# Four fused transformer layers of cross-attention and feed-forward blocks

A Trainium2 kernel in Tile, and a series of changes to it. Each change is traced through the code, then its result is given.

The kernel keeps 2048 tokens in SBUF as four groups `K.x[g]` of four 128-row tiles and runs eight attention and feed-forward blocks in place on them. TensorE does the products and transposes into PSUM, from a `wide` tag of three slots and a `narrow` tag of two. VectorE and ScalarE evacuate PSUM and do the norms, softmaxes and activations, and GpSimd takes some SBUF-only elementwise work. Four blocks run on generators (three functions, since the L2 and L3 attention share `heads_tile`) that `interleave` steps round by round: each round starts at most one new unit, then advances every running unit to its next `yield`. Tile derives all semaphores from the reads and writes, and a tile waits at its first write until an earlier tile of its tag gives up a slot.

## The inputs

The reference program's inputs, by name, type and shape:

~~~text
x: float32 [32, 64, 128]
ctx_1024: float32 [32, 64, 128]
L0_xattn_ln1_g: float32 [128]
L0_xattn_ln1_b: float32 [128]
L0_xattn_ln2_g: float32 [128]
L0_xattn_ln2_b: float32 [128]
L0_xattn_Wq: float32 [128, 1024]
L0_xattn_Wkv: float32 [128, 2048]
L0_xattn_Wo: float32 [1024, 128]
L0_ffn_ln_gamma: float32 [128]
L0_ffn_ln_beta: float32 [128]
L0_ffn_fc1_q: int32 [128, 512]
L0_ffn_fc1_scales: float32 [1, 512]
L0_ffn_fc1_bias: float32 [512]
L0_ffn_fc2_q: int32 [512, 128]
L0_ffn_fc2_scales: float32 [4, 128]
L0_ffn_fc2_bias: float32 [128]
L1_xattn_Wq: float32 [128, 128]
L1_xattn_bq: float32 [128]
L1_xattn_Wk: float32 [128, 128]
L1_xattn_bk: float32 [128]
L1_xattn_Wv: float32 [128, 128]
L1_xattn_bv: float32 [128]
L1_xattn_Wo: float32 [128, 128]
L1_xattn_bo: float32 [128]
L1_ffn_w_r1: float32 [128, 32]
L1_ffn_b_r1: float32 [32]
L1_ffn_w_r2: float32 [32, 8]
L1_ffn_b_r2: float32 [8]
L1_ffn_w_h1: float32 [128, 32]
L1_ffn_b_h1: float32 [32]
L1_ffn_w_h2: float32 [32, 1]
L1_ffn_b_h2: float32 [1]
L1_ffn_expert_w1: float32 [8, 256, 64]
L1_ffn_expert_b1: float32 [8, 64]
L1_ffn_expert_w2: float32 [8, 64, 384]
L1_ffn_expert_b2: float32 [8, 384]
L1_ffn_w_s1: float32 [256, 64]
L1_ffn_b_s1: float32 [64]
L1_ffn_w_s2: float32 [64, 384]
L1_ffn_b_s2: float32 [384]
L1_ffn_shared_weight: float32 []
L1_ffn_w_f1: float32 [128, 256]
L1_ffn_b_f1: float32 [256]
L1_ffn_w_f2: float32 [256, 128]
L1_ffn_b_f2: float32 [128]
L1_ffn_integration_weight: float32 [128]
L1_ffn_mu: float32 [128]
L2_xattn_Wq: float32 [128, 128]
L2_xattn_bq: float32 [128]
L2_xattn_Wk: float32 [128, 128]
L2_xattn_bk: float32 [128]
L2_xattn_Wv: float32 [128, 128]
L2_xattn_bv: float32 [128]
L2_xattn_Wo: float32 [128, 128]
L2_xattn_bo: float32 [128]
L2_ffn_W_in: float32 [128, 512]
L2_ffn_b_in: float32 [512]
L2_ffn_W_out: float32 [512, 128]
L2_ffn_b_out: float32 [128]
L3_xattn_Wq: float32 [128, 128]
L3_xattn_bq: float32 [128]
L3_xattn_Wk: float32 [128, 128]
L3_xattn_bk: float32 [128]
L3_xattn_Wv: float32 [128, 128]
L3_xattn_bv: float32 [128]
L3_xattn_Wo: float32 [128, 128]
L3_xattn_bo: float32 [128]
L3_ffn_gate_w: float32 [8, 128]
L3_ffn_weight: float32 [8, 128, 128]
~~~

## The kernel

This version passes the check below.

~~~python
import math
from contextlib import ExitStack
from types import SimpleNamespace
import numpy as np
import concourse.bass as bass
import concourse.tile as tile
from concourse import bass_isa, mybir
from concourse._compat import with_exitstack
from concourse.masks import make_identity
F32 = mybir.dt.float32
I32 = mybir.dt.int32
AF = mybir.ActivationFunctionType
ALU = mybir.AluOpType
AX = mybir.AxisListType
P = 128
NT = 16
NG = 4
GT = 4
GN = GT * P
UT = 2
UN = UT * P
S = 64
EPS = 1e-5
NEG = -1.0e30
ROUND = 12582912.0
DT = 0.1
NE = 9
COLS = [
    ("L0_xattn_ln1_g", 1), ("L0_xattn_ln1_b", 1), ("L0_xattn_ln2_g", 1), ("L0_xattn_ln2_b", 1),
    ("L0_ffn_ln_gamma", 1), ("L0_ffn_ln_beta", 1), ("L0_ffn_fc1_bias", 4), ("L0_ffn_fc2_bias", 1),
    ("L1_xattn_bq", 1), ("L1_xattn_bk", 1), ("L1_xattn_bv", 1), ("L1_xattn_bo", 1),
    ("L1_ffn_b_r1", 1), ("L1_ffn_b_r2", 1), ("L1_ffn_b_h1", 1), ("L1_ffn_w_h2", 1), ("L1_ffn_b_h2", 1),
    ("L1_ffn_expert_b1", 4), ("L1_ffn_b_s1", 1), ("L1_ffn_expert_b2", 24), ("L1_ffn_b_s2", 3),
    ("L1_ffn_shared_weight", 1), ("L1_ffn_b_f1", 2), ("L1_ffn_b_f2", 1),
    ("L1_ffn_integration_weight", 1), ("L1_ffn_mu", 1),
    ("L2_xattn_bq", 1), ("L2_xattn_bk", 1), ("L2_xattn_bv", 1), ("L2_xattn_bo", 1),
    ("L2_ffn_b_in", 4), ("L2_ffn_b_out", 1),
    ("L3_xattn_bq", 1), ("L3_xattn_bk", 1), ("L3_xattn_bv", 1), ("L3_xattn_bo", 1),
]
COL_AT = {}
for _name, _n in COLS:
    COL_AT[_name] = sum(n for _, n in COLS[: len(COL_AT)])
NCOL = sum(n for _, n in COLS)
SINGLE = ("L1_ffn_b_h2", "L1_ffn_shared_weight")
def col(K, name, i=0):
    at = COL_AT[name] + i
    return K.cols[:, at : at + 1]
def wide(K, shape, name):
    return K.ps.tile(shape, F32, tag="wide", name=name, bufs=3)
def narrow(K, shape, name):
    return K.ps.tile(shape, F32, tag="narrow", name=name, bufs=2)
def interleave(units, depth=2):
    units = iter(units)
    running, more = [], True
    while running or more:
        if more and len(running) < depth:
            unit = next(units, None)
            if unit is None:
                more = False
            else:
                running.append(unit)
        running = [u for u in running if next(u, StopIteration) is not StopIteration]
def ln_stats(K, pool, xg):
    nc = K.nc
    n = xg.shape[1]
    st = pool.tile([P, n, 6], F32, name="ln_st")
    mv = pool.tile([P, n, 2], F32, name="ln_mv")
    for t in range(n):
        nc.vector.bn_stats(st[:, t, :], xg[:, t, :])
        nc.vector.bn_aggr(mv[:, t, :], st[:, t, :])
    rs = pool.tile([P, n], F32, name="ln_rs")
    nc.vector.tensor_scalar(rs, mv[:, :, 1], EPS, None, ALU.add)
    rstd = pool.tile([P, n], F32, name="ln_rstd")
    nc.gpsimd.tensor_tensor(rstd, rs, K.neghalf.to_broadcast([P, n]), ALU.pow)
    return mv, rstd
def ln_twice(K, pool, mv, rstd):
    nc = K.nc
    v2 = pool.tile([P, GT], F32, name="ln_v2")
    nc.vector.tensor_tensor(v2, mv[:, :, 1], rstd, ALU.mult)
    nc.vector.tensor_tensor(v2, v2, rstd, ALU.mult)
    nc.vector.tensor_scalar(v2, v2, EPS, None, ALU.add)
    r2 = pool.tile([P, GT], F32, name="ln_r2")
    nc.gpsimd.tensor_tensor(r2, v2, K.neghalf.to_broadcast([P, GT]), ALU.pow)
    nc.vector.tensor_tensor(r2, r2, rstd, ALU.mult)
    return r2
def ln_apply(K, out, xg, mv, rstd):
    for t in range(xg.shape[1]):
        K.nc.vector.tensor_scalar(
            out[:, t, :], xg[:, t, :], mv[:, t, 0:1], rstd[:, t : t + 1], ALU.subtract, ALU.mult
        )
def normed(K, pool, xg, name):
    mv, rstd = ln_stats(K, pool, xg)
    xn = pool.tile(list(xg.shape), F32, name=name)
    ln_apply(K, xn, xg, mv, rstd)
    return xn
def turned(K, src, name):
    ps = narrow(K, [P, src.shape[1] * P], name)
    for t in range(src.shape[1]):
        K.nc.tensor.transpose(ps[:, t * P : (t + 1) * P], src[:, t, :], K.ident)
    return ps
def softmax(K, pool, src, mask, n, k, name):
    nc = K.nc
    e = pool.tile([P, n, k], F32, name=f"{name}_e")
    if mask is not None:
        nc.vector.tensor_tensor(e, src, mask.unsqueeze(1).to_broadcast([P, n, k]), ALU.add)
        src = e
    nm = pool.tile([P, n], F32, name=f"{name}_nm")
    nc.vector.tensor_reduce(nm, src, AX.X, ALU.max, negate=True)
    nc.vector.tensor_tensor(e, src, nm.unsqueeze(2).to_broadcast([P, n, k]), ALU.add)
    nc.scalar.activation(e, e, AF.Exp)
    rs = pool.tile([P, n], F32, name=f"{name}_rs")
    nc.vector.tensor_reduce(rs, e, AX.X, ALU.add)
    nc.vector.reciprocal(rs, rs)
    return e, rs
def bias_row(K, pool, terms, name):
    nc = K.nc
    ps = narrow(K, [P, P], f"{name}_ps")
    for i, (vec, mat) in enumerate(terms):
        nc.tensor.matmul(
            ps, vec.to_broadcast([P, P]), mat, start=(i == 0), stop=(i == len(terms) - 1)
        )
    row = pool.tile([P, P], F32, name=name)
    nc.vector.tensor_copy(row, ps)
    return row
def top2(K, pool, lg, below, name):
    nc = K.nc
    n = lg.shape[1]
    full = [P, n, 8]
    hots, tops = [], []
    for i in range(2):
        m = pool.tile([P, n], F32, name=f"{name}_m{i}")
        nc.vector.tensor_reduce(m, lg, AX.X, ALU.max)
        s = pool.tile(full, F32, name=f"{name}_s{i}")
        nc.vector.tensor_tensor(s, lg, m.unsqueeze(2).to_broadcast(full), ALU.is_equal)
        nc.vector.tensor_tensor(s, s, K.rank.unsqueeze(1).to_broadcast(full), ALU.mult)
        ms = pool.tile([P, n], F32, name=f"{name}_ms{i}")
        nc.vector.tensor_reduce(ms, s, AX.X, ALU.max)
        hot = pool.tile(full, F32, name=f"{name}_hot{i}")
        nc.vector.tensor_tensor(hot, s, ms.unsqueeze(2).to_broadcast(full), ALU.is_equal)
        if i == 0:
            rest = pool.tile(full, F32, name=f"{name}_rest")
            nc.vector.scalar_tensor_tensor(rest, hot, below, lg, ALU.mult, ALU.add)
            lg = rest
        hots.append(hot)
        tops.append(m)
    return hots, tops
def constants(K, pool):
    nc = K.nc
    K.ident = pool.tile([P, P], F32, name="ident")
    make_identity(nc, K.ident)
    K.neghalf = pool.tile([P, 1], F32, name="neghalf")
    nc.vector.memset(K.neghalf, -0.5)
    K.pair_mask = pool.tile([P, P], F32, name="pair_mask")
    nc.vector.memset(K.pair_mask, NEG)
    for b in range(2):
        nc.vector.memset(K.pair_mask[b * S : (b + 1) * S, b * S : (b + 1) * S], 0.0)
    K.causal = pool.tile([P, S], F32, name="causal")
    K.outside = pool.tile([P, S], F32, name="outside")
    nc.gpsimd.memset(K.causal, 0.0)
    nc.gpsimd.memset(K.outside, 0.0)
    for b in range(2):
        half = slice(b * S, (b + 1) * S)
        nc.gpsimd.affine_select(
            out=K.causal[half, :], in_=K.causal[half, :], compare_op=ALU.is_ge, fill=NEG,
            base=0, pattern=[[-1, S]], channel_multiplier=1,
        )
        for sign in (1, -1):
            nc.gpsimd.affine_select(
                out=K.outside[half, :], in_=K.outside[half, :], compare_op=ALU.is_ge, fill=1.0,
                base=16, pattern=[[-sign, S]], channel_multiplier=sign,
            )
    K.head = pool.tile([P, 16], F32, name="head")
    nc.gpsimd.memset(K.head, 1.0)
    nc.gpsimd.affine_select(
        out=K.head, in_=K.head, compare_op=ALU.is_ge, fill=0.0,
        base=0, pattern=[[-8, 16]], channel_multiplier=1,
    )
    nc.gpsimd.affine_select(
        out=K.head, in_=K.head, compare_op=ALU.is_ge, fill=0.0,
        base=7, pattern=[[8, 16]], channel_multiplier=-1,
    )
    K.parity = pool.tile([P, P], F32, name="parity")
    nc.vector.memset(K.parity, 0.0)
    by_head = K.parity.rearrange("p (j r d) -> p j r d", r=2, d=8)
    for r in range(2):
        nc.vector.memset(by_head[r * S : (r + 1) * S, :, r, :], 1.0)
    K.rank = pool.tile([P, 8], F32, name="rank")
    for e in range(8):
        nc.vector.memset(K.rank[:, e : e + 1], float(8 - e))
def context(K):
    K.ctxT = []
    for g in range(NG):
        ps = turned(K, K.ctx[g], "ctx_ps")
        ct = K.const.tile([P, GN], F32, name=f"ctxT{g}")
        K.nc.scalar.copy(ct, ps)
        K.ctxT.append(ct)
def l0_xattn(K):
    with (
        K.tc.tile_pool(name="l0x_g", bufs=2, reuse_waits="tile") as gp,
        K.tc.tile_pool(name="l0x_t", bufs=2, reuse_waits="tile") as tp,
    ):
        interleave(l0_xattn_tile(K, gp, tp, g, t) for g in range(NG) for t in range(GT))
def l0_xattn_inputs(K, gp, g):
    nc = K.nc
    xg = K.x[g]
    kv = gp.tile([P, 2 * GT, 2 * S], F32, name="kv")
    cn = normed(K, gp, K.ctx[g], "cn")
    ps = turned(K, cn, "cn_ps")
    nc.vector.tensor_scalar(
        kv[:, :, 0:S], ps.rearrange("p (b s) -> p b s", s=S),
        col(K, "L0_xattn_ln1_g"), col(K, "L0_xattn_ln1_b"), ALU.mult, ALU.add,
    )
    mv, rstd = ln_stats(K, gp, xg)
    r12 = ln_twice(K, gp, mv, rstd)
    lat = gp.tile([P, GT, P], F32, name="lat")
    ln_apply(K, lat, xg, mv, r12)
    ps = turned(K, lat, "lat_ps")
    nc.vector.tensor_scalar(
        kv[:, :, S : 2 * S], ps.rearrange("p (b s) -> p b s", s=S),
        col(K, "L0_xattn_ln2_g"), col(K, "L0_xattn_ln2_b"), ALU.mult, ALU.add,
    )
    return kv
def l0_xattn_tile(K, gp, tp, g, t):
    nc = K.nc
    if t == 0:
        K.kv = l0_xattn_inputs(K, gp, g)
    kv, x = K.kv[:, 2 * t : 2 * t + 2, :], K.x[g][:, t, :]
    qT = tp.tile([P, 8, P], F32, name="qT")
    ps = wide(K, [P, 8, P], "q_ps")
    for c in range(8):
        nc.tensor.matmul(
            ps[:, c, :].rearrange("p (b s) -> p b s", s=S),
            K.Wq[:, c * P : (c + 1) * P], kv[:, :, S : 2 * S], start=True, stop=True,
        )
    nc.scalar.activation(qT, ps, AF.Copy, scale=1.0 / math.sqrt(64.0))
    kT = tp.tile([P, 8, 2 * P], F32, name="kT")
    kvf = kv.rearrange("p b s -> p (b s)")
    for hf in range(2):
        ps = wide(K, [P, 4, 2 * P], "k_ps")
        for j in range(4):
            c = hf * 4 + j
            nc.tensor.matmul(
                ps[:, j, :], K.Wkv[:, c * P : (c + 1) * P], kvf, start=True, stop=True
            )
        nc.scalar.copy(kT[:, hf * 4 : hf * 4 + 4, :], ps)
    vs = []
    for b in range(2):
        ps = wide(K, [P, 1024], "v_ps")
        for n in range(2):
            nc.tensor.matmul(
                ps[:, n * 512 : (n + 1) * 512], kv[:, b, :],
                K.Wkv[:, 1024 + n * 512 : 1024 + (n + 1) * 512], start=True, stop=True,
            )
        v = tp.tile([P, 1024], F32, name=f"v{b}")
        nc.vector.tensor_copy(v, ps)
        vs.append(v)
    yield
    o = tp.tile([P, 16, S], F32, name="o")
    for hf in range(2):
        ps = wide(K, [P, 2, 4, P], "s_ps")
        for j in range(4):
            for r in range(2):
                rows = slice(r * S, (r + 1) * S)
                for b in range(2):
                    nc.tensor.matmul(
                        ps[b * S : (b + 1) * S, r, j, :],
                        qT[rows, hf * 4 + j, b * S : (b + 1) * S],
                        kT[rows, hf * 4 + j, b * P : (b + 1) * P],
                        start=True, stop=True,
                    )
        e, rs = softmax(K, tp, ps.rearrange("p r j k -> p (r j) k"), None, 8, P, "s0")
        yield
        ps = wide(K, [P, 8, P], "p_ps")
        for i in range(8):
            nc.tensor.transpose(ps[:, i, :], e[:, i, :], K.ident)
        pT = tp.tile([P, 8, P], F32, name="pT")
        nc.scalar.copy(pT, ps)
        yield
        po = narrow(K, [P, 4, 2, S], "o_ps")
        for j in range(4):
            for r in range(2):
                h = (hf * 4 + j) * 2 + r
                for b in range(2):
                    nc.tensor.matmul(
                        po[b * S : (b + 1) * S, j, r, :],
                        pT[:, r * 4 + j, b * S : (b + 1) * S],
                        vs[b][:, h * S : (h + 1) * S],
                        start=True, stop=True,
                    )
        nc.vector.tensor_tensor(
            o[:, hf * 8 : hf * 8 + 8, :].rearrange("p (j r) d -> p j r d", r=2), po,
            rs.rearrange("p (r j) -> p j r", r=2).unsqueeze(3).to_broadcast([P, 4, 2, S]), ALU.mult,
        )
    yield
    ps = wide(K, [P, 8, P], "oT_ps")
    for c in range(8):
        nc.tensor.transpose(ps[:, c, :], o[:, 2 * c : 2 * c + 2, :].rearrange("p h d -> p (h d)"), K.ident)
    oT = tp.tile([P, 8, P], F32, name="oT")
    nc.scalar.copy(oT, ps)
    yield
    ps = narrow(K, [P, P], "wo_ps")
    for c in range(8):
        nc.tensor.matmul(ps, oT[:, c, :], K.Wo[:, c, :], start=(c == 0), stop=(c == 7))
    nc.vector.tensor_tensor(x, ps, x, ALU.add)
def l0_ffn(K):
    nc = K.nc
    with (
        K.tc.tile_pool(name="l0f_w", bufs=1, reuse_waits="tile") as wp,
        K.tc.tile_pool(name="l0f", bufs=2, reuse_waits="tile") as gp,
    ):
        w1 = wp.tile([P, 512], F32, name="w1")
        nc.vector.tensor_scalar(w1, K.fc1_q, -128.0, None, ALU.add)
        nc.vector.tensor_tensor(w1, w1, K.fc1_s, ALU.mult)
        w2 = wp.tile([P, 4, P], F32, name="w2")
        nc.vector.tensor_scalar(w2, K.fc2_q, -128.0, 0.5, ALU.add, ALU.mult)
        nc.vector.tensor_tensor(w2, w2, K.fc2_s, ALU.mult)
        b2 = bias_row(K, wp, [(col(K, "L0_ffn_fc2_bias"), K.ident)], "b2")
        nc.vector.tensor_scalar(b2, b2, 0.5, None, ALU.mult)
        for g in range(NG):
            xg = K.x[g]
            mv, rstd = ln_stats(K, gp, xg)
            r12 = ln_twice(K, gp, mv, rstd)
            xn = gp.tile([P, GT, P], F32, name="xn")
            ln_apply(K, xn, xg, mv, rstd)
            h = gp.tile([P, GT, P], F32, name="h")
            ln_apply(K, h, xg, mv, r12)
            ps = turned(K, h, "h_ps")
            hT = gp.tile([P, GN], F32, name="hT")
            nc.vector.tensor_scalar(
                hT, ps, col(K, "L0_ffn_ln_gamma"), col(K, "L0_ffn_ln_beta"), ALU.mult, ALU.add
            )
            yT = gp.tile([P, 4, GN], F32, name="yT")
            for c in range(4):
                ps = wide(K, [P, GN], "y_ps")
                nc.tensor.matmul(ps, w1[:, c * P : (c + 1) * P], hT, start=True, stop=True)
                nc.scalar.activation(yT[:, c, :], ps, AF.Silu, bias=col(K, "L0_ffn_fc1_bias", c))
            nc.gpsimd.tensor_tensor(xn, xn, b2.unsqueeze(1).to_broadcast([P, GT, P]), ALU.add)
            nc.gpsimd.tensor_tensor(xg, xg, xn, ALU.add)
            ps = narrow(K, [P, GT, P], "z_ps")
            for t in range(GT):
                for c in range(4):
                    nc.tensor.matmul(
                        ps[:, t, :], yT[:, c, t * P : (t + 1) * P], w2[:, c, :],
                        start=(c == 0), stop=(c == 3),
                    )
            nc.vector.tensor_tensor(xg, ps, xg, ALU.add)
def l1_xattn(K):
    nc = K.nc
    w = K.w["L1_xattn"]
    with (
        K.tc.tile_pool(name="l1x_w", bufs=1, reuse_waits="tile") as wp,
        K.tc.tile_pool(name="l1x", bufs=2, reuse_waits="tile") as gp,
    ):
        bo = bias_row(K, wp, [(col(K, "L1_xattn_bv"), w["Wo"]), (col(K, "L1_xattn_bo"), K.ident)], "l1_bo")
        for g in range(NG):
            xg = K.x[g]
            qn = normed(K, gp, xg, "qn")
            ps = turned(K, qn, "qn_ps")
            qnT = gp.tile([P, GN], F32, name="qnT")
            nc.scalar.copy(qnT, ps)
            ps = wide(K, [P, GN], "q1_ps")
            nc.tensor.matmul(ps, w["Wq"], qnT, start=True, stop=True)
            qT = gp.tile([P, GN], F32, name="q1T")
            nc.vector.tensor_scalar(
                qT, ps, col(K, "L1_xattn_bq"), 1.0 / math.sqrt(128.0), ALU.add, ALU.mult
            )
            ps = wide(K, [P, GN], "k1_ps")
            nc.tensor.matmul(ps, w["Wk"], K.ctxT[g], start=True, stop=True)
            kT = gp.tile([P, GN], F32, name="k1T")
            nc.scalar.activation(kT, ps, AF.Identity, bias=col(K, "L1_xattn_bk"))
            ps = wide(K, [P, GT, P], "v1_ps")
            for t in range(GT):
                nc.tensor.matmul(
                    ps[:, t, :], K.ctxT[g][:, t * P : (t + 1) * P], w["Wv"], start=True, stop=True
                )
            v = gp.tile([P, GT, P], F32, name="v1")
            nc.scalar.copy(v, ps)
            ps = narrow(K, [P, GT, P], "s1_ps")
            for t in range(GT):
                cols = slice(t * P, (t + 1) * P)
                nc.tensor.matmul(ps[:, t, :], qT[:, cols], kT[:, cols], start=True, stop=True)
            e, rs = softmax(K, gp, ps, K.pair_mask, GT, P, "s1")
            ps = turned(K, e, "p1_ps")
            pT = gp.tile([P, GN], F32, name="p1T")
            nc.scalar.copy(pT, ps)
            ps = narrow(K, [P, GT, P], "o1_ps")
            for t in range(GT):
                nc.tensor.matmul(ps[:, t, :], pT[:, t * P : (t + 1) * P], v[:, t, :], start=True, stop=True)
            o = gp.tile([P, GT, P], F32, name="o1")
            for t in range(GT):
                nc.vector.scalar_tensor_tensor(
                    o[:, t, :], ps[:, t, :], rs[:, t : t + 1], qn[:, t, :], ALU.mult, ALU.add
                )
            project(K, gp, o, w["Wo"], bo, xg)
def project(K, gp, o, wo, bo, xg):
    nc = K.nc
    ps = turned(K, o, "oT_ps")
    oT = gp.tile([P, GN], F32, name="prT")
    nc.scalar.copy(oT, ps)
    nc.gpsimd.tensor_tensor(xg, xg, bo.unsqueeze(1).to_broadcast([P, GT, P]), ALU.add)
    ps = narrow(K, [P, GT, P], "pr_ps")
    for t in range(GT):
        nc.tensor.matmul(ps[:, t, :], oT[:, t * P : (t + 1) * P], wo, start=True, stop=True)
    nc.vector.tensor_tensor(xg, ps, xg, ALU.add)
def l1_ffn(K):
    nc = K.nc
    with (
        K.tc.tile_pool(name="l1f_w", bufs=1, reuse_waits="tile") as wp,
        K.tc.tile_pool(name="l1f_s", bufs=2, reuse_waits="tile") as sp,
        K.tc.tile_pool(name="l1f_g", bufs=2, reuse_waits="tile") as gp,
        K.tc.tile_pool(name="l1f_e", bufs=2, reuse_waits="tile") as ep,
    ):
        C = SimpleNamespace(wp=wp, sp=sp, gp=gp, ep=ep)
        C.half = wp.tile([P, NCOL], F32, name="half_cols")
        nc.vector.tensor_scalar(C.half, K.cols, 0.5, None, ALU.mult)
        at = COL_AT["L1_ffn_shared_weight"]
        C.sw = wp.tile([P, 1], F32, name="sw")
        nc.scalar.activation(C.sw, C.half[:, at : at + 1], AF.Tanh)
        nc.vector.tensor_scalar(C.sw, C.sw, 0.5, 0.5, ALU.mult, ALU.add)
        C.rw = wp.tile([P, 1], F32, name="rw")
        nc.vector.tensor_scalar(C.rw, C.sw, -1.0, 1.0, ALU.mult, ALU.add)
        at = COL_AT["L1_ffn_b_r2"]
        C.br2 = bias_row(K, wp, [(K.cols[:, at : at + 1], K.ident)], "br2")
        interleave(
            l1_ffn_unit(K, C, K.x[g][:, u * UT : (u + 1) * UT, :]) for g in range(NG) for u in range(GT // UT)
        )
def l1_half(C, name, i=0):
    at = COL_AT[name] + i
    return C.half[:, at : at + 1]
def l1_expert(K, e):
    if e < 8:
        rows = slice((e % 2) * S, (e % 2) * S + S)
        return rows, e // 2, K.w2e[rows, e // 2, :], ("L1_ffn_expert_b2", 3 * e)
    rows = slice(0, S)
    return rows, 4, K.ws2[rows, :], ("L1_ffn_b_s2", 0)
def sum_experts(engine, t):
    engine.tensor_tensor(t[:, 0:4, :], t[:, 0:4, :], t[:, 4:8, :], ALU.add)
    engine.tensor_tensor(t[:, 0:2, :], t[:, 0:2, :], t[:, 2:4, :], ALU.add)
    engine.tensor_tensor(t[:, 0, :], t[:, 0, :], t[:, 1, :], ALU.add)
    engine.tensor_tensor(t[:, 0, :], t[:, 0, :], t[:, 8, :], ALU.add)
    return t[:, 0, :]
def l1_ffn_unit(K, C, xg):
    nc, sp, gp, ep = K.nc, C.sp, C.gp, C.ep
    xn = normed(K, gp, xg, "xf")
    ps = turned(K, xn, "xf_ps")
    xT = gp.tile([P, UN], F32, name="xT")
    nc.vector.tensor_copy(xT, ps)
    ps = narrow(K, [32, UN], "r_ps")
    nc.tensor.matmul(ps, K.w_r1, xT, start=True, stop=True)
    hr = gp.tile([32, UN], F32, name="hr")
    nc.scalar.activation(hr, ps, AF.Gelu, bias=col(K, "L1_ffn_b_r1")[0:32, :])
    ps = narrow(K, [P, UT, 8], "lg_ps")
    for t in range(UT):
        nc.tensor.matmul(ps[:, t, :], hr[:, t * P : (t + 1) * P], K.w_r2, start=True, stop=True)
    full = [P, UT, 8]
    lg = sp.tile(full, F32, name="lg")
    nc.vector.tensor_tensor(lg, ps, C.br2[:, 0:8].unsqueeze(1).to_broadcast(full), ALU.add)
    nm = sp.tile([P, UT], F32, name="lg_nm")
    nc.vector.tensor_reduce(nm, lg, AX.X, ALU.max, negate=True)
    nc.vector.tensor_tensor(lg, lg, nm.unsqueeze(2).to_broadcast(full), ALU.add)
    nc.scalar.activation(lg, lg, AF.Exp)
    (hot1, hot2), (p1, p2) = top2(K, sp, lg, -2.0, "rt")
    nc.vector.tensor_tensor(p1, p1, p2, ALU.add)
    nc.vector.reciprocal(p1, p1)
    nc.vector.tensor_scalar(p1, p1, C.rw, None, ALU.mult)
    nc.vector.tensor_tensor(hot1, hot1, hot2, ALU.add)
    nc.vector.tensor_tensor(hot1, hot1, lg, ALU.mult)
    wt = sp.tile([P, UT, NE], F32, name="wt")
    nc.vector.tensor_tensor(wt[:, :, 0:8], hot1, p1.unsqueeze(2).to_broadcast(full), ALU.mult)
    nc.vector.tensor_copy(wt[:, :, 8], C.sw.to_broadcast([P, UT]))
    wb = ep.tile([P, NE, UN], F32, name="wb")
    for e in range(NE):
        ps = narrow(K, [P, UN], "wb_ps")
        for t in range(UT):
            nc.tensor.matmul(
                ps[:, t * P : (t + 1) * P], wt[:, t, e : e + 1].to_broadcast([P, P]), K.ident,
                start=True, stop=True,
            )
        nc.scalar.copy(wb[:, e, :], ps)
    yield
    vT = None
    for it in range(2):
        hT = gp.tile([P, 5, UN], F32, name="hT")
        parts = [xT] if vT is None else [xT, vT]
        for c in range(5):
            m = P if c < 4 else S
            ps = narrow(K, [P, UN], "h1_ps")
            for k, part in enumerate(parts):
                w1 = K.w1e[:, k, c * P : (c + 1) * P] if c < 4 else K.ws1[:, k, :]
                nc.tensor.matmul(ps[:m, :], w1, part, start=(k == 0), stop=(k == len(parts) - 1))
            b1 = col(K, "L1_ffn_expert_b1", c) if c < 4 else col(K, "L1_ffn_b_s1")
            nc.scalar.activation(hT[:m, c, :], ps[:m, :], AF.Gelu, bias=b1[:m, :])
        yield
        ab = ep.tile([P, NE, UN], F32, name="ab")
        be = ep.tile([P, NE, UN], F32, name="be")
        tg = ep.tile([P, NE, UN], F32, name="tg")
        ta = ep.tile([P, NE, UN], F32, name="ta") if it else None
        for e in range(NE):
            rows, c, w2, (bias, at) = l1_expert(K, e)
            ps = wide(K, [P, 2, UN], "bg_ps")
            for i in range(2):
                nc.tensor.matmul(
                    ps[:, i, :], w2[:, (1 + i) * P : (2 + i) * P], hT[rows, c, :], start=True, stop=True
                )
            nc.vector.tensor_scalar(be[:, e, :], ps[:, 0, :], col(K, bias, at + 1), 0.0, ALU.add, ALU.max)
            nc.scalar.activation(ab[:, e, :], ps[:, 0, :], AF.Abs, bias=col(K, bias, at + 1))
            nc.scalar.activation(tg[:, e, :], ps[:, 1, :], AF.Tanh, bias=l1_half(C, bias, at + 2), scale=0.5)
            if it:
                ps = narrow(K, [P, UN], "a_ps")
                nc.tensor.matmul(ps, w2[:, 0:P], hT[rows, c, :], start=True, stop=True)
                nc.scalar.activation(ta[:, e, :], ps, AF.Tanh, bias=l1_half(C, bias, at), scale=0.5)
        yield
        nc.scalar.activation(ab, ab, AF.Exp, scale=-1.0)
        nc.scalar.activation(ab, ab, AF.Ln, bias=1.0)
        nc.vector.tensor_tensor(be, be, ab, ALU.add)
        err = gp.tile([P, UN], F32, name="err")
        nc.vector.tensor_scalar(err, xT, col(K, "L1_ffn_mu"), None, ALU.subtract)
        step = gp.tile([P, UN], F32, name="step")
        xnext = gp.tile([P, UN], F32, name="xnext")
        if it == 0:
            nc.vector.tensor_tensor(ab, be, wb, ALU.mult)
            nc.vector.scalar_tensor_tensor(tg, tg, 1.0, ab, ALU.add, ALU.mult)
            s2 = sum_experts(nc.vector, tg)
            nc.vector.tensor_tensor(step, s2, err, ALU.mult)
            nc.vector.scalar_tensor_tensor(xnext, step, -0.5 * DT, xT, ALU.mult, ALU.add)
            s1 = sum_experts(nc.gpsimd, ab)
            vT = gp.tile([P, UN], F32, name="vT")
            nc.vector.scalar_tensor_tensor(vT, s1, -1.0, err, ALU.mult, ALU.mult)
        else:
            nc.vector.scalar_tensor_tensor(tg, tg, 1.0, wb, ALU.add, ALU.mult)
            nc.vector.scalar_tensor_tensor(ta, ta, 1.0, tg, ALU.add, ALU.mult)
            nc.vector.tensor_tensor(be, be, tg, ALU.mult)
            s1 = sum_experts(nc.gpsimd, ta)
            s2 = sum_experts(nc.vector, be)
            nc.vector.tensor_tensor(step, s2, err, ALU.mult)
            nc.vector.scalar_tensor_tensor(xnext, step, -0.5 * DT, xT, ALU.mult, ALU.add)
            nc.vector.tensor_tensor(step, s1, vT, ALU.mult)
            nc.vector.scalar_tensor_tensor(xnext, step, 0.25 * DT, xnext, ALU.mult, ALU.add)
        yield
        ps = narrow(K, [32, UN], "h_ps")
        nc.tensor.matmul(ps, K.w_h1, xnext, start=True, stop=True)
        hh = gp.tile([32, UN], F32, name="hh")
        nc.scalar.activation(hh, ps, AF.Gelu, bias=col(K, "L1_ffn_b_h1")[0:32, :])
        ps = narrow(K, [P, UN], "halt_ps")
        nc.tensor.matmul(ps, col(K, "L1_ffn_w_h2")[0:32, :].to_broadcast([32, P]), hh, start=True, stop=True)
        halt = gp.tile([P, UN], F32, name="halt")
        nc.scalar.activation(halt, ps, AF.Tanh, bias=l1_half(C, "L1_ffn_b_h2"), scale=0.5)
        f1 = gp.tile([P, 2, UN], F32, name="f1")
        for c in range(2):
            ps = narrow(K, [P, UN], "f1_ps")
            nc.tensor.matmul(ps, K.w_f1[:, c * P : (c + 1) * P], xnext, start=True, stop=True)
            nc.scalar.activation(f1[:, c, :], ps, AF.Gelu, bias=col(K, "L1_ffn_b_f1", c))
        ps = narrow(K, [P, UN], "f2_ps")
        for c in range(2):
            nc.tensor.matmul(ps, K.w_f2[:, c, :], f1[:, c, :], start=(c == 0), stop=(c == 1))
        ref = gp.tile([P, UN], F32, name="ref")
        nc.vector.tensor_scalar(
            ref, ps, col(K, "L1_ffn_b_f2"), l1_half(C, "L1_ffn_integration_weight"), ALU.add, ALU.mult
        )
        nc.vector.scalar_tensor_tensor(ref, halt, 1.0, ref, ALU.add, ALU.mult)
        xi = gp.tile([P, UN], F32, name="xi", bufs=4)
        nc.vector.tensor_tensor(xi, xT, ref, ALU.add)
        xT = xi
        yield
    ps = narrow(K, [P, UT, P], "xo_ps")
    for t in range(UT):
        nc.tensor.transpose(ps[:, t, :], xT[:, t * P : (t + 1) * P], K.ident)
    nc.vector.tensor_tensor(xg, ps, xg, ALU.add)
def heads_xattn(K, block, mask):
    w = K.w[f"{block}_xattn"]
    with (
        K.tc.tile_pool(name=f"{block}x_w", bufs=1, reuse_waits="tile") as wp,
        K.tc.tile_pool(name=f"{block}x", bufs=2, reuse_waits="tile") as gp,
        K.tc.tile_pool(name=f"{block}x_t", bufs=3, reuse_waits="tile") as tp,
    ):
        bo = bias_row(
            K, wp, [(col(K, f"{block}_xattn_bv"), w["Wo"]), (col(K, f"{block}_xattn_bo"), K.ident)], "hx_bo"
        )
        C = SimpleNamespace(block=block, w=w, gp=gp, tp=tp, mask=mask, bo=bo)
        interleave((heads_tile(K, C, g, t) for g in range(NG) for t in range(GT)), 3)
def heads_inputs(K, C, g):
    nc, gp, w = K.nc, C.gp, C.w
    qn = normed(K, gp, K.x[g], "hqn")
    ps = turned(K, qn, "hqn_ps")
    qnT = gp.tile([P, GN], F32, name="hqnT")
    nc.scalar.copy(qnT, ps)
    ps = wide(K, [P, GN], "hq_ps")
    nc.tensor.matmul(ps, w["Wq"], qnT, start=True, stop=True)
    qT = gp.tile([P, GN], F32, name="hqT")
    nc.vector.tensor_scalar(qT, ps, col(K, f"{C.block}_xattn_bq"), 1.0 / math.sqrt(8.0), ALU.add, ALU.mult)
    ps = wide(K, [P, GN], "hk_ps")
    nc.tensor.matmul(ps, w["Wk"], K.ctxT[g], start=True, stop=True)
    kT = gp.tile([P, GN], F32, name="hkT")
    nc.scalar.activation(kT, ps, AF.Identity, bias=col(K, f"{C.block}_xattn_bk"))
    twice = gp.tile([P, 2 * GT, 2, S], F32, name="ctx2")
    nc.gpsimd.tensor_copy(
        twice,
        K.ctxT[g].rearrange("p (b s) -> p b s", s=S).unsqueeze(2).to_broadcast([P, 2 * GT, 2, S]),
    )
    vb = gp.tile([P, 2 * GT, P], F32, name="hvb")
    for hf in range(2):
        ps = narrow(K, [P, GT, P], "hv_ps")
        for i in range(GT):
            both = twice[:, hf * GT + i, :, :].rearrange("p r s -> p (r s)")
            nc.tensor.matmul(ps[:, i, :], both, w["Wv"], start=True, stop=True)
        nc.vector.tensor_tensor(
            vb[:, hf * GT : (hf + 1) * GT, :], ps,
            K.parity.unsqueeze(1).to_broadcast([P, GT, P]), ALU.mult,
        )
    o = gp.tile([P, GT, P], F32, name="ho")
    return qT, kT, vb, o
def heads_tile(K, C, g, t):
    nc, tp = K.nc, C.tp
    if t == 0:
        C.group = heads_inputs(K, C, g)
    qT, kT, vb, o = C.group
    ps = wide(K, [P, 16, S], "hs_ps")
    for b in range(2):
        cols = slice((2 * t + b) * S, (2 * t + b + 1) * S)
        kb = tp.tile([P, 16, S], F32, name=f"kb{b}")
        nc.gpsimd.tensor_tensor(
            kb, kT[:, cols].unsqueeze(1).to_broadcast([P, 16, S]),
            K.head.unsqueeze(2).to_broadcast([P, 16, S]), ALU.mult,
        )
        for n in range(2):
            nc.tensor.matmul(
                ps[b * S : (b + 1) * S, n * 8 : (n + 1) * 8, :], qT[:, cols],
                kb[:, n * 8 : (n + 1) * 8, :], start=True, stop=True,
            )
    yield
    e, rs = softmax(K, tp, ps, C.mask, 16, S, "hs")
    yield
    ps = wide(K, [P, 8, P], "hp_ps")
    for j in range(8):
        nc.tensor.transpose(ps[:, j, :], e[:, 2 * j : 2 * j + 2, :].rearrange("p h k -> p (h k)"), K.ident)
    pT = tp.tile([P, 8, P], F32, name="hpT")
    nc.scalar.copy(pT, ps)
    yield
    po = narrow(K, [P, P], "ho_ps")
    for b in range(2):
        for j in range(8):
            nc.tensor.matmul(
                po[b * S : (b + 1) * S, j * 16 : (j + 1) * 16],
                pT[:, j, b * S : (b + 1) * S],
                vb[:, 2 * t + b, j * 16 : (j + 1) * 16],
                start=True, stop=True,
            )
    nc.vector.tensor_tensor(
        o[:, t, :].rearrange("p (h d) -> p h d", d=8),
        po.rearrange("p (h d) -> p h d", d=8),
        rs.unsqueeze(2).to_broadcast([P, 16, 8]), ALU.mult,
    )
    if t == GT - 1:
        project(K, C.gp, o, C.w["Wo"], C.bo, K.x[g])
def l2_xattn(K):
    heads_xattn(K, "L2", K.causal)
def l3_xattn(K):
    heads_xattn(K, "L3", K.outside)
def quantise(K, t, scale, inverse, top):
    nc = K.nc
    nc.vector.tensor_scalar(t, t, scale, ROUND, ALU.mult, ALU.add)
    nc.vector.tensor_scalar(t, t, ROUND, float(top), ALU.subtract, ALU.min)
    nc.vector.tensor_scalar(t, t, float(-top - 1), inverse, ALU.max, ALU.mult)
def scales(K, pool, amax, n, top, name):
    nc = K.nc
    nc.vector.tensor_scalar(amax, amax, 1e-8, None, ALU.max)
    sc = pool.tile([P, n], F32, name=f"{name}_sc")
    nc.vector.reciprocal(sc, amax)
    nc.vector.tensor_scalar(sc, sc, float(top), None, ALU.mult)
    inv = pool.tile([P, n], F32, name=f"{name}_inv")
    nc.vector.reciprocal(inv, sc)
    return sc, inv
def global_amax(K, pool, per_group, name):
    nc = K.nc
    one = pool.tile([P, 1], F32, name=f"{name}_one")
    nc.vector.tensor_reduce(one, per_group, AX.X, ALU.max)
    out = pool.tile([P, 1], F32, name=f"{name}_all")
    nc.gpsimd.partition_all_reduce(out, one, P, bass_isa.ReduceOp.max)
    return out
def l2_ffn(K):
    nc = K.nc
    with (
        K.tc.tile_pool(name="l2f_w", bufs=1, reuse_waits="tile") as wp,
        K.tc.tile_pool(name="l2f", bufs=2, reuse_waits="tile") as gp,
    ):
        for t, name in ((K.W_inT, "wi"), (K.W_out, "wo")):
            amax = wp.tile([P, 4], F32, name=f"{name}_amax")
            nc.vector.tensor_reduce(amax, t, AX.X, ALU.max, apply_absolute_value=True)
            sc, inv = scales(K, wp, amax, 4, 127, name)
            for c in range(4):
                quantise(K, t[:, c, :], sc[:, c : c + 1], inv[:, c : c + 1], 127)
        w_in = wp.tile([P, 512], F32, name="w_in")
        ps = narrow(K, [P, 512], "wi_ps")
        for c in range(4):
            nc.tensor.transpose(ps[:, c * P : (c + 1) * P], K.W_inT[:, c, :], K.ident)
        nc.vector.tensor_copy(w_in, ps)
        bo = bias_row(K, wp, [(col(K, "L2_ffn_b_out"), K.ident)], "l2_bo")
        am = wp.tile([P, NG], F32, name="x_am")
        xns = []
        for g in range(NG):
            mv, rstd = ln_stats(K, gp, K.x[g])
            xn = wp.tile([P, GT, P], F32, name=f"l2_xn{g}")
            ln_apply(K, xn, K.x[g], mv, rstd)
            nc.vector.tensor_reduce(am[:, g : g + 1], xn, AX.XY, ALU.max, apply_absolute_value=True)
            nc.gpsimd.tensor_tensor(K.x[g], K.x[g], bo.unsqueeze(1).to_broadcast([P, GT, P]), ALU.add)
            xns.append(xn)
        sc, inv = scales(K, wp, global_amax(K, wp, am, "x"), 1, 32767, "x")
        am = wp.tile([P, NG], F32, name="h_am")
        hs = []
        for g in range(NG):
            quantise(K, xns[g], sc, inv, 32767)
            ps = turned(K, xns[g], "xq_ps")
            xT = gp.tile([P, GN], F32, name="xqT")
            nc.scalar.copy(xT, ps)
            h = wp.tile([P, 4, GN], F32, name=f"l2_h{g}")
            for c in range(4):
                ps = wide(K, [P, GN], "l2h_ps")
                nc.tensor.matmul(ps, w_in[:, c * P : (c + 1) * P], xT, start=True, stop=True)
                nc.scalar.activation(h[:, c, :], ps, AF.Gelu, bias=col(K, "L2_ffn_b_in", c))
            nc.vector.tensor_reduce(am[:, g : g + 1], h, AX.XY, ALU.max, apply_absolute_value=True)
            hs.append(h)
        sc, inv = scales(K, wp, global_amax(K, wp, am, "h"), 1, 32767, "h")
        for g in range(NG):
            ps = narrow(K, [P, GT, P], "l2o_ps")
            quantise(K, hs[g], sc, inv, 32767)
            for t in range(GT):
                for c in range(4):
                    nc.tensor.matmul(
                        ps[:, t, :], hs[g][:, c, t * P : (t + 1) * P], K.W_out[:, c, :],
                        start=(c == 0), stop=(c == 3),
                    )
            nc.vector.tensor_tensor(K.x[g], ps, K.x[g], ALU.add)
def l3_ffn(K):
    nc = K.nc
    full = [P, GT, 8]
    with (
        K.tc.tile_pool(name="l3f", bufs=2, reuse_waits="tile") as gp,
        K.tc.tile_pool(name="l3f_t", bufs=2, reuse_waits="tile") as tp,
    ):
        for g in range(NG):
            xg = K.x[g]
            xn = normed(K, gp, xg, "l3_xn")
            ps = turned(K, xn, "l3_ps")
            xT = gp.tile([P, GN], F32, name="l3_xT")
            nc.scalar.copy(xT, ps)
            ps = narrow(K, full, "l3_lg")
            for t in range(GT):
                nc.tensor.matmul(ps[:, t, :], xT[:, t * P : (t + 1) * P], K.gate, start=True, stop=True)
            lg = gp.tile(full, F32, name="l3_lgs")
            nc.vector.tensor_copy(lg, ps)
            (hot1, hot2), (m1, m2) = top2(K, gp, lg, NEG, "l3t")
            e2 = gp.tile([P, GT], F32, name="l3_e2")
            nc.vector.tensor_tensor(e2, m2, m1, ALU.subtract)
            nc.scalar.activation(e2, e2, AF.Exp)
            den = gp.tile([P, GT], F32, name="l3_den")
            nc.vector.tensor_scalar(den, e2, 1.0, None, ALU.add)
            nc.vector.reciprocal(den, den)
            nc.vector.tensor_tensor(hot2, hot2, e2.unsqueeze(2).to_broadcast(full), ALU.mult)
            nc.vector.tensor_tensor(hot1, hot1, hot2, ALU.add)
            nc.vector.tensor_tensor(hot1, hot1, den.unsqueeze(2).to_broadcast(full), ALU.mult)
            for t in range(GT):
                ps = wide(K, [P, 8, P], "l3_eo")
                for n in range(2):
                    nc.tensor.matmul(
                        ps[:, n * 4 : (n + 1) * 4, :].rearrange("p e h -> p (e h)"),
                        xT[:, t * P : (t + 1) * P], K.W3[:, n * 512 : (n + 1) * 512], start=True, stop=True,
                    )
                y = tp.tile([P, 8, P], F32, name="l3_y")
                nc.vector.tensor_tensor(
                    y, ps, hot1[:, t, :].unsqueeze(2).to_broadcast([P, 8, P]), ALU.mult
                )
                nc.gpsimd.tensor_tensor(y[:, 0:4, :], y[:, 0:4, :], y[:, 4:8, :], ALU.add)
                nc.gpsimd.tensor_tensor(y[:, 0:2, :], y[:, 0:2, :], y[:, 2:4, :], ALU.add)
                nc.vector.tensor_tensor(y[:, 0, :], y[:, 0, :], y[:, 1, :], ALU.add)
                nc.vector.tensor_tensor(xg[:, t, :], xg[:, t, :], y[:, 0, :], ALU.add)
FIRST = [l0_xattn, l0_ffn]
LATER = [l1_xattn, l1_ffn, l2_xattn, l2_ffn, l3_xattn, l3_ffn]
@with_exitstack
def fused_kernel(ctx: ExitStack, tc: tile.TileContext, ins: dict, out: bass.AP):
    nc = tc.nc
    K = SimpleNamespace(nc=nc, tc=tc, w={})
    const = K.const = ctx.enter_context(tc.tile_pool(name="const", bufs=1))
    K.ps = ctx.enter_context(tc.tile_pool(name="ps", bufs=2, space=bass.MemoryType.PSUM))
    def load(pool, name, shape, src, dt=F32):
        t = pool.tile(shape, dt, name=name)
        nc.sync.dma_start(t, src)
        return t
    def tokens(ap, g):
        return ap[g * GN : (g + 1) * GN, :].rearrange("(t p) d -> p t d", p=P)
    K.x = [None] * NG
    K.ctx = [None] * NG
    with tc.tile_pool(name="first", bufs=1) as first:
        K.x[0] = load(const, "x0", [P, GT, P], tokens(ins["x"], 0))
        K.ctx[0] = load(first, "ctx0", [P, GT, P], tokens(ins["ctx_1024"], 0))
        K.cols = load(const, "cols", [P, NCOL], ins["cols"])
        K.Wq = load(first, "Wq", [P, 1024], ins["L0_xattn_Wq"])
        K.Wkv = load(first, "Wkv", [P, 2048], ins["L0_xattn_Wkv"])
        K.Wo = load(first, "Wo", [P, 8, P], ins["L0_xattn_Wo"].rearrange("(c p) d -> p c d", p=P))
        for g in range(1, NG):
            K.x[g] = load(const, f"x{g}", [P, GT, P], tokens(ins["x"], g))
            K.ctx[g] = load(first, f"ctx{g}", [P, GT, P], tokens(ins["ctx_1024"], g))
        K.fc1_q = load(first, "fc1_q", [P, 512], ins["L0_ffn_fc1_q"], I32)
        K.fc1_s = load(first, "fc1_s", [P, 512], ins["L0_ffn_fc1_scales"].partition_broadcast(P))
        K.fc2_q = load(first, "fc2_q", [P, 4, P], ins["L0_ffn_fc2_q"].rearrange("(c p) d -> p c d", p=P), I32)
        K.fc2_s = load(first, "fc2_s", [P, 4, P], ins["L0_ffn_fc2_scales"].partition_broadcast(P))
        def attention(block):
            K.w[f"{block}_xattn"] = {
                n: load(const, f"{block}_{n}", [P, P], ins[f"{block}_xattn_{n}"]) for n in ("Wq", "Wk", "Wv", "Wo")
            }
        def chunks(ap):
            return ap.rearrange("(c p) n -> p c n", p=P)
        attention("L1")
        K.w_r1 = load(const, "w_r1", [P, 32], ins["L1_ffn_w_r1"])
        K.w_r2 = load(const, "w_r2", [32, 8], ins["L1_ffn_w_r2"])
        K.w1e = load(const, "w1e", [P, 2, 512], chunks(ins["L1_ffn_expert_w1"]))
        K.ws1 = load(const, "ws1", [P, 2, S], chunks(ins["L1_ffn_w_s1"]))
        K.w2e = load(const, "w2e", [P, 4, 384], chunks(ins["L1_ffn_expert_w2"]))
        K.ws2 = load(const, "ws2", [S, 384], ins["L1_ffn_w_s2"])
        K.w_h1 = load(const, "w_h1", [P, 32], ins["L1_ffn_w_h1"])
        K.w_f1 = load(const, "w_f1", [P, 256], ins["L1_ffn_w_f1"])
        K.w_f2 = load(const, "w_f2", [P, 2, P], chunks(ins["L1_ffn_w_f2"]))
        attention("L2")
        K.W_inT = load(const, "W_inT", [P, 4, P], chunks(ins["L2_ffn_W_in"]))
        K.W_out = load(const, "W_out", [P, 4, P], chunks(ins["L2_ffn_W_out"]))
        attention("L3")
        K.gate = load(const, "gate", [P, 8], ins["L3_ffn_gate_w"])
        K.W3 = load(const, "W3", [P, 1024], ins["L3_ffn_weight"])
        constants(K, const)
        context(K)
        for layer in FIRST:
            layer(K)
    for layer in LATER:
        layer(K)
    for g in range(NG):
        nc.sync.dma_start(tokens(out, g), K.x[g])
def _arranged(inputs):
    a = {k: np.asarray(v) for k, v in inputs.items()}
    rows = []
    for name, n in COLS:
        v = a[name].reshape(-1)
        if name in SINGLE:
            v = np.broadcast_to(v, (P,))
        full = np.zeros((n * P,), np.float32)
        full[: v.size] = v
        rows.append(full.reshape(n, P))
    out = {"cols": np.concatenate(rows).T}
    for name in ("x", "ctx_1024"):
        out[name] = a[name].reshape(NT * P, P)
    for name in (
        "L0_xattn_Wq", "L0_xattn_Wkv", "L0_xattn_Wo", "L0_ffn_fc1_q", "L0_ffn_fc2_q", "L0_ffn_fc2_scales",
        "L1_ffn_w_r1", "L1_ffn_w_r2", "L1_ffn_w_s1", "L1_ffn_w_s2", "L1_ffn_w_h1", "L1_ffn_w_f1", "L1_ffn_w_f2",
        "L2_ffn_W_out",
    ):
        out[name] = a[name]
    out["L0_ffn_fc1_scales"] = a["L0_ffn_fc1_scales"].reshape(-1)
    for block in ("L1", "L2", "L3"):
        for n in ("Wq", "Wk", "Wv", "Wo"):
            out[f"{block}_xattn_{n}"] = a[f"{block}_xattn_{n}"].T
    out["L1_ffn_expert_w1"] = a["L1_ffn_expert_w1"].transpose(1, 0, 2).reshape(2 * P, 512)
    out["L1_ffn_expert_w2"] = a["L1_ffn_expert_w2"].reshape(512, 384)
    out["L2_ffn_W_in"] = a["L2_ffn_W_in"].T
    out["L3_ffn_gate_w"] = a["L3_ffn_gate_w"].T
    out["L3_ffn_weight"] = a["L3_ffn_weight"].transpose(1, 0, 2).reshape(P, 8 * P)
    return {k: np.ascontiguousarray(v) for k, v in out.items()}
def kernel(**inputs):
    import concourse.bacc as _bacc
    from concourse.bass_utils import run_bass_kernel_spmd as _run
    nc = _bacc.Bacc("TRN2", target_bir_lowering=False, num_devices=1)
    arrays = {f"in_{k}": v for k, v in _arranged(inputs).items()}
    ins = {
        k[3:]: nc.dram_tensor(k, v.shape, mybir.dt.from_np(v.dtype), kind="ExternalInput").ap()
        for k, v in arrays.items()
    }
    out = nc.dram_tensor("out", (NT * P, P), F32, kind="ExternalOutput").ap()
    with tile.TileContext(nc) as tc:
        fused_kernel(tc, ins, out)
    r = _run(nc, [arrays], core_ids=[0])
    return r.results[0]["out"].reshape(32, S, P)
~~~

## The check

Each version is built for the chip and then run in the instruction-level simulator with its race detector on. The run must end, and the outputs must be finite and agree with the reference within bounds. A version can fail by a data race (a PSUM bank conflict among them), a semaphore race, a deadlock, NaN or inf, wrong values, a read of memory that it has not written, or a refusal by the build. The simulator fills memory that was never written with NaN and refuses most reads of bytes that still belong to an earlier tile. Tile gives a tile its slot at its first write; tiles of one tag take their slots in the order in which the code first writes them, while other ready work may be reordered; a deadlock over slots is found when the kernel is built.

## Change 1, to the kernel above

~~~diff
--- before.py
+++ after.py
@@ -98,7 +98,7 @@
     for t in range(src.shape[1]):
         K.nc.tensor.transpose(ps[:, t * P : (t + 1) * P], src[:, t, :], K.ident)
     return ps
-def softmax(K, pool, src, mask, n, k, name):
+def softmax(K, pool, src, mask, n, k, sub_engine, name):
     nc = K.nc
     e = pool.tile([P, n, k], F32, name=f"{name}_e")
     if mask is not None:
@@ -106,7 +106,7 @@
         src = e
     nm = pool.tile([P, n], F32, name=f"{name}_nm")
     nc.vector.tensor_reduce(nm, src, AX.X, ALU.max, negate=True)
-    nc.vector.tensor_tensor(e, src, nm.unsqueeze(2).to_broadcast([P, n, k]), ALU.add)
+    sub_engine.tensor_tensor(e, src, nm.unsqueeze(2).to_broadcast([P, n, k]), ALU.add)
     nc.scalar.activation(e, e, AF.Exp)
     rs = pool.tile([P, n], F32, name=f"{name}_rs")
     nc.vector.tensor_reduce(rs, e, AX.X, ALU.add)
@@ -268,7 +268,7 @@
                         kT[rows, hf * 4 + j, b * P : (b + 1) * P],
                         start=True, stop=True,
                     )
-        e, rs = softmax(K, tp, ps.rearrange("p r j k -> p (r j) k"), None, 8, P, "s0")
+        e, rs = softmax(K, tp, ps.rearrange("p r j k -> p (r j) k"), None, 8, P, nc.vector, "s0")
         yield
         ps = wide(K, [P, 8, P], "p_ps")
         for i in range(8):
@@ -379,7 +379,7 @@
             for t in range(GT):
                 cols = slice(t * P, (t + 1) * P)
                 nc.tensor.matmul(ps[:, t, :], qT[:, cols], kT[:, cols], start=True, stop=True)
-            e, rs = softmax(K, gp, ps, K.pair_mask, GT, P, "s1")
+            e, rs = softmax(K, gp, ps, K.pair_mask, GT, P, nc.vector, "s1")
             ps = turned(K, e, "p1_ps")
             pT = gp.tile([P, GN], F32, name="p1T")
             nc.scalar.copy(pT, ps)
@@ -571,13 +571,13 @@
     with (
         K.tc.tile_pool(name=f"{block}x_w", bufs=1, reuse_waits="tile") as wp,
         K.tc.tile_pool(name=f"{block}x", bufs=2, reuse_waits="tile") as gp,
-        K.tc.tile_pool(name=f"{block}x_t", bufs=3, reuse_waits="tile") as tp,
+        K.tc.tile_pool(name=f"{block}x_t", bufs=2, reuse_waits="tile") as tp,
     ):
         bo = bias_row(
             K, wp, [(col(K, f"{block}_xattn_bv"), w["Wo"]), (col(K, f"{block}_xattn_bo"), K.ident)], "hx_bo"
         )
         C = SimpleNamespace(block=block, w=w, gp=gp, tp=tp, mask=mask, bo=bo)
-        interleave((heads_tile(K, C, g, t) for g in range(NG) for t in range(GT)), 3)
+        interleave(heads_tile(K, C, g, t) for g in range(NG) for t in range(GT))
 def heads_inputs(K, C, g):
     nc, gp, w = K.nc, C.gp, C.w
     qn = normed(K, gp, K.x[g], "hqn")
@@ -628,7 +628,7 @@
                 kb[:, n * 8 : (n + 1) * 8, :], start=True, stop=True,
             )
     yield
-    e, rs = softmax(K, tp, ps, C.mask, 16, S, "hs")
+    e, rs = softmax(K, tp, ps, C.mask, 16, S, nc.vector, "hs")
     yield
     ps = wide(K, [P, 8, P], "hp_ps")
     for j in range(8):
~~~

The change gives `softmax` a `sub_engine` argument, passed as `nc.vector` at all three calls, and lowers the `{block}x_t` pool to two buffers and the `heads_tile` interleave to its default depth. Two things are to be checked: whether two slots per tag in `tp` cover every `kb`, `hs_e` and `hpT` still in use, and whether `softmax`'s subtraction runs on an engine able to read its PSUM `src`.

`heads_tile` has three yields, so four sections. At depth 2, unit 0 runs in rounds 1 to 4, unit 1 in rounds 2 to 5, and unit 2 starts in round 5. A unit writes one `kb0`, `kb1`, `hs_e`, `hs_rs` and `hpT`, so with two slots unit 2 takes over unit 0's. Unit 0's `kb` tiles are last read by the matmuls of round 1 and replaced in round 5. Its `hs_e` is last read by the transposes of round 3 and replaced in round 6, its `hs_rs` is read in round 4 and replaced in round 6, and its `hpT` is read in round 4 and replaced in round 7. Every slot wait points at an instruction written earlier, so two slots suffice.

The call named `"s0"` passes `None` as mask, so there `src` is the PSUM tile itself. The calls `"s1"` and `"hs"` pass a mask, and `src = e` moves the operand to SBUF. The Trainium skill's page "PSUM — Partial Sum Buffer" lets VectorE read PSUM with one tensor input from it; `nm` lies in SBUF. All three subtractions are legal on `nc.vector`.

Verdict: it passes the check.

Result: the version passed the check.

## Change 2, on top of change 1

~~~diff
--- before.py
+++ after.py
@@ -269,13 +269,11 @@
                         start=True, stop=True,
                     )
         e, rs = softmax(K, tp, ps.rearrange("p r j k -> p (r j) k"), None, 8, P, nc.vector, "s0")
-        yield
         ps = wide(K, [P, 8, P], "p_ps")
         for i in range(8):
             nc.tensor.transpose(ps[:, i, :], e[:, i, :], K.ident)
         pT = tp.tile([P, 8, P], F32, name="pT")
         nc.scalar.copy(pT, ps)
-        yield
         po = narrow(K, [P, 4, 2, S], "o_ps")
         for j in range(4):
             for r in range(2):
~~~

The change removes the two yields in `l0_xattn_tile` around the transposes of `e`, so softmax, `p_ps`, `pT` and `o_ps` of both halves are issued in one stretch. Two things are to be checked: whether the three `wide` slots can be granted in the new order of `s_ps` and `p_ps` across two units, and whether `s0_e`, `s0_rs` and `pT` outlive their last reads within two slots.

Three yields remain in `l0_xattn_tile`, so unit 0 runs in rounds 1 to 4, unit 1 in rounds 2 to 5 and unit 2 from round 5. In the joined stretch `s_ps` is last read by the subtraction in `softmax`, written before `p_ps` begins. `p_ps` is last read by `nc.scalar.copy(pT, ps)`, written before the next half's `s_ps`. `q_ps`, `k_ps`, `v_ps` and `oT_ps` are likewise evacuated in the section that fills them. No `wide` tile is open at a yield, so a fourth `wide` tile waits only on a reader already issued, whichever unit owns it.

A unit writes `s0_e`, `s0_rs` and `pT` twice in its stretch, once per half. The transposes read `s0_e`, the `po` matmuls read `pT`, and the multiply into `o` reads `rs`, all before that half ends. Unit 1's first half, in round 3, takes the slots of unit 0's first half, whose last reads were written in round 2. Two slots cover every reader and no wait points forward.

Verdict: it passes the check.

Result: the version passed the check.

## Change 3, on top of change 1

~~~diff
--- before.py
+++ after.py
@@ -477,7 +477,6 @@
                 start=True, stop=True,
             )
         nc.scalar.copy(wb[:, e, :], ps)
-    yield
     vT = None
     for it in range(2):
         hT = gp.tile([P, 5, UN], F32, name="hT")
@@ -490,7 +489,6 @@
                 nc.tensor.matmul(ps[:m, :], w1, part, start=(k == 0), stop=(k == len(parts) - 1))
             b1 = col(K, "L1_ffn_expert_b1", c) if c < 4 else col(K, "L1_ffn_b_s1")
             nc.scalar.activation(hT[:m, c, :], ps[:m, :], AF.Gelu, bias=b1[:m, :])
-        yield
         ab = ep.tile([P, NE, UN], F32, name="ab")
         be = ep.tile([P, NE, UN], F32, name="be")
         tg = ep.tile([P, NE, UN], F32, name="tg")
~~~

The change removes the yields of `l1_ffn_unit` before the two-iteration loop and after the `hT` activations, joining routing, first layer and expert loop. Two things are to be checked: whether each unit's `wb` and `hT` keep their slots until their last reads with two units running, and whether the first writes of `ab`, `be`, `tg` and `ta` need only slots whose releases do not depend on later work.

`l1_ffn_unit` now has seven sections: unit 0 runs in rounds 1 to 7, unit 1 in rounds 2 to 8, and unit 2 starts in round 8. `wb` is written once per unit, in rounds 1, 2 and 8. Unit 0's is last read in round 5, by the second iteration's multiply into `tg`, three rounds before unit 2 needs its slot. `hT` is written in rounds 1 and 2, then 4 and 5, then 8. Its readers, the expert matmuls, stand in the same section as its writes, so each earlier `hT` is finished with when its slot is reused.

`ab`, `be` and `tg` are first written in rounds 1, 2, 4, 5 and 8. Unit 0's first set is last read in round 2, through `s2` and `s1`, and replaced in round 4. Unit 1's is last read in round 3 and replaced in round 5. Unit 0's second set is last read in round 5 and replaced in round 8. `ta` comes first in rounds 4 and 5, then in round 11, with unit 0's last read in round 5. Every release comes from earlier code, so no circle of slots forms.

Verdict: it passes the check.

Result: the version passed the check.

## Change 4, on top of change 1

~~~diff
--- before.py
+++ after.py
@@ -199,32 +199,29 @@
         K.tc.tile_pool(name="l0x_g", bufs=2, reuse_waits="tile") as gp,
         K.tc.tile_pool(name="l0x_t", bufs=2, reuse_waits="tile") as tp,
     ):
-        interleave(l0_xattn_tile(K, gp, tp, g, t) for g in range(NG) for t in range(GT))
-def l0_xattn_inputs(K, gp, g):
-    nc = K.nc
-    xg = K.x[g]
-    kv = gp.tile([P, 2 * GT, 2 * S], F32, name="kv")
-    cn = normed(K, gp, K.ctx[g], "cn")
-    ps = turned(K, cn, "cn_ps")
-    nc.vector.tensor_scalar(
-        kv[:, :, 0:S], ps.rearrange("p (b s) -> p b s", s=S),
-        col(K, "L0_xattn_ln1_g"), col(K, "L0_xattn_ln1_b"), ALU.mult, ALU.add,
-    )
-    mv, rstd = ln_stats(K, gp, xg)
-    r12 = ln_twice(K, gp, mv, rstd)
-    lat = gp.tile([P, GT, P], F32, name="lat")
-    ln_apply(K, lat, xg, mv, r12)
-    ps = turned(K, lat, "lat_ps")
-    nc.vector.tensor_scalar(
-        kv[:, :, S : 2 * S], ps.rearrange("p (b s) -> p b s", s=S),
-        col(K, "L0_xattn_ln2_g"), col(K, "L0_xattn_ln2_b"), ALU.mult, ALU.add,
-    )
-    return kv
-def l0_xattn_tile(K, gp, tp, g, t):
-    nc = K.nc
-    if t == 0:
-        K.kv = l0_xattn_inputs(K, gp, g)
-    kv, x = K.kv[:, 2 * t : 2 * t + 2, :], K.x[g][:, t, :]
+        for g in range(NG):
+            nc = K.nc
+            xg = K.x[g]
+            kv = gp.tile([P, 2 * GT, 2 * S], F32, name="kv")
+            cn = normed(K, gp, K.ctx[g], "cn")
+            ps = turned(K, cn, "cn_ps")
+            nc.vector.tensor_scalar(
+                kv[:, :, 0:S], ps.rearrange("p (b s) -> p b s", s=S),
+                col(K, "L0_xattn_ln1_g"), col(K, "L0_xattn_ln1_b"), ALU.mult, ALU.add,
+            )
+            mv, rstd = ln_stats(K, gp, xg)
+            r12 = ln_twice(K, gp, mv, rstd)
+            lat = gp.tile([P, GT, P], F32, name="lat")
+            ln_apply(K, lat, xg, mv, r12)
+            ps = turned(K, lat, "lat_ps")
+            nc.vector.tensor_scalar(
+                kv[:, :, S : 2 * S], ps.rearrange("p (b s) -> p b s", s=S),
+                col(K, "L0_xattn_ln2_g"), col(K, "L0_xattn_ln2_b"), ALU.mult, ALU.add,
+            )
+            for t in range(GT):
+                l0_xattn_tile(K, tp, kv[:, 2 * t : 2 * t + 2, :], xg[:, t, :])
+def l0_xattn_tile(K, tp, kv, x):
+    nc = K.nc
     qT = tp.tile([P, 8, P], F32, name="qT")
     ps = wide(K, [P, 8, P], "q_ps")
     for c in range(8):
@@ -254,7 +251,6 @@
         v = tp.tile([P, 1024], F32, name=f"v{b}")
         nc.vector.tensor_copy(v, ps)
         vs.append(v)
-    yield
     o = tp.tile([P, 16, S], F32, name="o")
     for hf in range(2):
         ps = wide(K, [P, 2, 4, P], "s_ps")
~~~

The change inlines `l0_xattn_inputs` into a loop in `l0_xattn`, calls `l0_xattn_tile` directly instead of through `interleave`, and removes that function's first yield. Two things are to be checked: whether each `l0_xattn_tile` call executes its body through the final add into `x`, and whether `kv` in its two slots stays intact until every tile of its group has read it.

The diff takes out one `yield` of `l0_xattn_tile`. Four others stay in its body: after `softmax`, after `nc.scalar.copy(pT, ps)`, before `oT_ps` and before `wo_ps`. A Python function that contains `yield` is a generator function, and calling it builds a generator without entering the body. The loop's line `l0_xattn_tile(K, tp, kv[:, 2 * t : 2 * t + 2, :], xg[:, t, :])` stands as a bare statement, so each of the 4 × 4 = 16 generators is dropped unstarted. The matmuls, the softmax and `nc.vector.tensor_tensor(x, ps, x, ALU.add)` are therefore never issued.

`kv` is still built for each group, outside the generator. With its readers all inside the body that is not entered, a group's `kv` gives up its slot after its own writes, so the two slots are granted without trouble.

The first place decides. `K.x[g]` still holds the loaded tokens when `l0_ffn` reads it, so the first block's attention is missing from every token. All memory read is initialised and the numbers stay finite, but the output differs from the reference.

Verdict: it gives wrong values.

Result: the version gave wrong values.

~~~text
output 0 (32, 64, 128): relative error 8.836e-02 (under 2e-2 is asked for); farthest at (20, 44, 97): -173.3685760498047 for -129.8070831298828
~~~

## Change 5, on top of change 1

~~~diff
--- before.py
+++ after.py
@@ -509,7 +509,6 @@
                 ps = narrow(K, [P, UN], "a_ps")
                 nc.tensor.matmul(ps, w2[:, 0:P], hT[rows, c, :], start=True, stop=True)
                 nc.scalar.activation(ta[:, e, :], ps, AF.Tanh, bias=l1_half(C, bias, at), scale=0.5)
-        yield
         nc.scalar.activation(ab, ab, AF.Exp, scale=-1.0)
         nc.scalar.activation(ab, ab, AF.Ln, bias=1.0)
         nc.vector.tensor_tensor(be, be, ab, ALU.add)
~~~

The change removes the yield in `l1_ffn_unit` between the loop over experts and the `Exp` and `Ln` activations on `ab`. Two things are to be checked: whether all `NE` slices of `ab` and `be` are written before the whole-tile operations read them, and whether the two slots each of `ab`, `be`, `tg` and `ta` can be granted in the order the two interleaved units now first write them.

The loop `for e in range(NE)` makes nine passes. Each writes one 256-column slice: `be[:, e, :]` on VectorE, `ab[:, e, :]` and `tg[:, e, :]` on ScalarE. Nine slices are the whole `[P, NE, UN]` tile. `nc.scalar.activation(ab, ab, AF.Exp, scale=-1.0)` reads all of `ab`, and the add into `be` reads all of `be` and `ab`. Tile records these reads after the slice writes in the code and makes each wait for them; the yield only cut the issue stretch and ordered nothing inside one unit.

Eight sections remain: unit 0 runs in rounds 1 to 8, unit 1 in rounds 2 to 9. `ab`, `be` and `tg` are first written in rounds 3, 4, 6 and 7, `ta` in rounds 6 and 7. Their last reads now fall in the same section. In the first iteration `s2` in `tg` feeds `step` and `s1` in `ab` feeds `vT`; in the second `s2` in `be` and `s1` in `ta` feed `step`. A third set in round 6 takes slots last read in round 3, and the fourth in round 7 takes those of round 4. Each grant depends on earlier code only.

Verdict: it passes the check.

Result: the version passed the check.

## Change 6, on top of change 1

~~~diff
--- before.py
+++ after.py
@@ -291,7 +291,6 @@
             o[:, hf * 8 : hf * 8 + 8, :].rearrange("p (j r) d -> p j r d", r=2), po,
             rs.rearrange("p (r j) -> p j r", r=2).unsqueeze(3).to_broadcast([P, 4, 2, S]), ALU.mult,
         )
-    yield
     ps = wide(K, [P, 8, P], "oT_ps")
     for c in range(8):
         nc.tensor.transpose(ps[:, c, :], o[:, 2 * c : 2 * c + 2, :].rearrange("p h d -> p (h d)"), K.ident)
~~~

The change removes the yield in `l0_xattn_tile` between the loop over halves and the transposes into `oT_ps`, so the last multiply into `o` and those transposes are issued in one stretch. Two things are to be checked: whether the `wide` slot for `oT_ps` can be granted given what the other unit holds, and whether both halves of `o` are complete before the transposes read them.

With one yield left before the loop over halves, four in its two trips and one before `wo_ps`, `l0_xattn_tile` has seven sections: unit 0 runs in rounds 1 to 7, unit 1 in rounds 2 to 8. Unit 0 writes `oT_ps` in round 6. The three `wide` tiles before it are unit 1's `p_ps` of round 4, unit 0's `p_ps` of round 5 and unit 1's `s_ps` of round 5. Both `p_ps` are emptied by `nc.scalar.copy(pT, ps)` and `s_ps` by `softmax`, each within the section that fills it. `oT_ps` needs the slot of round 4's `p_ps`, whose copy is already written, so unit 1 holds nothing that waits on unit 0.

The half `hf` = 0 writes heads 0 to 7 of `o` in section 4, and `hf` = 1 writes heads 8 to 15 in section 6, just ahead of the transposes. Those read heads `2 * c` and `2 * c + 1` for `c` from 0 to 7: four read each half. Tile orders each transpose after the VectorE multiply that wrote its heads, so `o` is complete where it is read.

Verdict: it passes the check.

Result: the version passed the check.
